# A change to a kernel

A Trainium2 kernel in raw Bass. Each change is traced through the code before it is run; then its result is given, and at the end why.

## The inputs

From the reference program:

~~~python
kernel_name = 'mk_metaformer_d4_conv_nhwc768_r4_90e6b5'
~~~

The reference program's inputs, by name, type and shape:

~~~text
x: float32 [1, 16, 16, 192]
L0_conv_wq: float32 [12, 16, 192]
L0_conv_bq: float32 [12, 16]
L0_conv_wk: float32 [12, 16, 192]
L0_conv_bk: float32 [12, 16]
L0_conv_wv: float32 [12, 16, 192]
L0_conv_bv: float32 [12, 16]
L0_conv_rel_pos_h: float32 [31, 16]
L0_conv_rel_pos_w: float32 [31, 16]
L0_conv_proj_w: float32 [192, 192]
L0_conv_proj_b: float32 [192]
L0_ffn_Wg: float32 [192, 8]
L0_ffn_W1: float32 [8, 192, 768]
L0_ffn_b1: float32 [8, 768]
L0_ffn_W2: float32 [8, 768, 192]
L0_ffn_b2: float32 [8, 192]
L1_conv_qkv_w: float32 [192, 576]
L1_conv_qkv_b: float32 [576]
L1_conv_proj_w: float32 [192, 192]
L1_conv_proj_b: float32 [192]
L1_conv_rel_pos_h: float32 [63, 16]
L1_conv_rel_pos_w: float32 [63, 16]
L1_ffn_Wr: float32 [192, 8]
L1_ffn_br: float32 [8]
L1_ffn_Wfc: float32 [8, 192, 768]
L1_ffn_bfc: float32 [8, 768]
L1_ffn_Wproj: float32 [8, 768, 192]
L1_ffn_bproj: float32 [8, 192]
L2_conv_qkv_w: float32 [192, 576]
L2_conv_qkv_b: float32 [576]
L2_conv_proj_w: float32 [192, 192]
L2_conv_proj_b: float32 [192]
L2_conv_rel_pos_h: float32 [63, 16]
L2_conv_rel_pos_w: float32 [63, 16]
L2_ffn_ln1_w: float32 [192]
L2_ffn_ln2_w: float32 [192]
L2_ffn_c_attn_w: float32 [576, 192]
L2_ffn_c_proj_w: float32 [192, 192]
L2_ffn_w_g: float32 [8, 192]
L2_ffn_c_fc: float32 [8, 192, 768]
L2_ffn_c_proj_e: float32 [8, 768, 192]
L3_conv_gate_w: float32 [8, 192]
L3_conv_w1: float32 [8, 768, 192]
L3_conv_b1: float32 [8, 768]
L3_conv_w2: float32 [8, 192, 768]
L3_conv_b2: float32 [8, 192]
L3_conv_ws1: float32 [768, 192]
L3_conv_bs1: float32 [768]
L3_conv_ws2: float32 [192, 768]
L3_conv_bs2: float32 [192]
L3_ffn_Wg_s: float32 [1, 192, 384]
L3_ffn_Wu_s: float32 [1, 192, 384]
L3_ffn_Wd_s: float32 [1, 384, 192]
L3_ffn_Wg_r: float32 [8, 192, 384]
L3_ffn_Wu_r: float32 [8, 192, 384]
L3_ffn_Wd_r: float32 [8, 384, 192]
L3_ffn_W_router: float32 [192, 8]
L3_ffn_expert_bias: float32 [8]
~~~

## The kernel

This version passes the check below. Parts that the changes do not touch are left out, as marked.

~~~python
from contextlib import ExitStack
import concourse.bass as bass
# ... lines 3 to 8 stand in the diff
AX = mybir.AxisListType
P = 128
SIDE = 16
T = SIDE * SIDE
TT = T // P
C = 192
KC = 2
CH = C // KC
CR = C - P
NH = 12
HD = C // NH
SLOT = 64
# ... lines 21 to 26 left out
E = 8
# ... lines 28 to 32 left out
CONST = {}
# ... lines 34 to 36 left out
    CONST[_name] = slice(_at, _at + _n)
    _at += _n
CONST_W = _at
ATTN = (dict(rel=True, eps=1e-6), dict(rel=True, eps=1e-6), dict(rel=True, eps=1e-6), dict(rel=False, eps=1e-5))
MOE = (
    dict(n=8, act="relu", b=True, rbias=False, over_all=True, cap=False, eps=1e-5),
    dict(n=8, act="gelu_tanh", b=True, rbias=True, over_all=False, cap=False, eps=1e-5),
    dict(n=8, act="gelu", b=False, rbias=False, over_all=False, cap=True, eps=1e-5),
    dict(n=9, act="gelu", b=True, rbias=False, over_all=False, cap=False, eps=1e-6),
    dict(n=9, act="glu", b=False, rbias=True, over_all=False, cap=False, eps=1e-5),
# ... lines 47 to 58 left out
DYN0 = [sum(kinds.count("dynamic") for kinds in GROUP_KINDS[:m]) for m in range(6)]
OPEN = (0, 1, None, 2, 3)
BIAS = (0, 1, None, 2, None)
# ... lines 62 to 67 stand in the diff
LN_OF = {(kind, n): TT * (k + (2 if k >= BLOCKS.index(("attn", 3)) else 1)) for k, (kind, n) in enumerate(BLOCKS)}
def metaformer_kernel(nc, a, out):
    ctx = ExitStack()
    with ctx:
        def sb(name, shape, dt=F32):
            return ctx.enter_context(nc.sbuf_tensor(name, shape, dt))
        def sem(name):
            return ctx.enter_context(nc.semaphore(name))
        x = sb("x", [P, TT, C])
        tln = sb("tln", [P, TT, C])
        stats = {eps: sb(f"stats_{name}", [P, TT, 9]) for name, eps in (("a", 1e-6), ("b", 1e-5))}
        moments = sb("moments", [P, TT, 2])
        minus_half = sb("minus_half", [P, TT])
        rstd = sb("rstd", [P, TT])
        xn = sb("xn", [P, TT, C + 1])
        xT = sb("xT", [P, KC, T])
        consts = sb("consts", [P, CONST_W])
        ident = consts[:, CONST["ident"]]
# ... lines 86 to 123 left out
        xn_hi, xn_lo = sb("xn_hi", [P, TT, 2 * P], F32R), sb("xn_lo", [P, TT, 2 * P], F32R)
# ... lines 125 to 130 left out
        rbias = sb("rbias", [P, 2, TT, E])
# ... lines 132 to 134 left out
        later = sb("later", [P, SLOTS - EARLY])
        many = sb("many", [E, E])
        block_id = sb("block_id", [1, 16])
# ... lines 138 to 148 stand in the diff
        rden = sb("rden", [P, TT])
        place = sb("place", [P, TT, E])
        spot = sb("spot", [P, TT, E])
# ... lines 152 to 156 left out
        over = sb("over", [E, E])
# ... lines 158 to 163 left out
        bank = [ctx.enter_context(nc.psum_tensor(f"bank{i}", [P, 512], F32)) for i in range(8)]
        B_QT0, B_QK, B_REL, B_V = (0, 2), (1, 2), (3, 4, 5, 6), (7, 5, 5, 5)
        B_KT, B_QT_FIRST, B_QT_SECOND, B_QT_REST = (0, 1, 2), 3, (0, 1), 4
# ... lines 167 to 173 stand in the diff
        mw_in = [sem(f"moe_small_in{i}") for i in range(5)]
        w1_in = [sem(f"expert_pair_w1_in{p}") for p in range(4)]
        w2_in = [sem(f"expert_pair_w2_in{p}") for p in range(4)]
# ... lines 177 to 181 left out
        dve_own, minus_half_ready = sem("dve_own"), sem("minus_half_ready")
        pool_ready, warm_ready = sem("pool_constants_ready"), sem("warm_up_operand_ready")
        kst_ready = sem("k_onehots_ready")
        var_ready, rstd_ready, xn_ready = sem("var_ready"), sem("rstd_ready"), sem("xn_ready")
        xT_psum, xT_act, xT_dve = sem("xT_psum"), sem("xT_act"), sem("xT_dve")
# ... lines 187 to 199 left out
        o_psum, o_ready = sem("o_psum"), sem("o_ready")
        proj_psum = sem("proj_psum")
        tables_ready, pad_ready, thirds_ready = sem("slot_tables_ready"), sem("weight_rows_cleared"), sem("lnm_cleared")
# ... lines 203 to 208 stand in the diff
        disp_ready, disp2_ready = sem("static_dispatch_ready"), sem("dynamic_dispatch_ready")
        part2_ready, comb1_ready = sem("dynamic_gate_parts_ready"), sem("dynamic_combine_half_ready")
        comb_ready, comb2_ready = sem("static_combine_ready"), sem("dynamic_combine_ready")
# ... lines 212 to 237 left out
        def split_rows(m):
            return not MOE[m]["b"]
# ... lines 240 to 269 left out
        def _(sp):
            def load_w1(m, p):
                pair, w = slice(2 * p, 2 * p + 2), a[f"M{m}_w1"]
                if m == 2:
                    sp.dma_start(rw1[0:CH, pair, 0:768], w[pair, :, 0:768].rearrange("e p n -> p e n")).then_inc(w1_in[p], 16)
                    sp.dma_start(rw1[CH:P, pair, 0:768], w[pair, 0:P - CH, 768:2 * 768].rearrange("e p n -> p e n")).then_inc(w1_in[p], 16)
                    for b in range(2):
                        at = 768 + b * 384
# ... lines 278 to 315 left out
            def load_small(m):
# ... lines 317 to 322 left out
                if MOE[m]["rbias"]:
                    for t in range(TT):
                        sp.dma_start(rbias[:, m // 4, t], a[f"M{m}_rbias"].partition_broadcast(P)).then_inc(mw_in[m], 16)
            def load_b2(m):
                sp.dma_start(ylast[P - 32:P - 32 + MOE[m]["n"], :], a[f"M{m}_b2"]).then_inc(b2_in, 16)
            sp.dma_start(x[:, :, :], a["x"].rearrange("(t p) c -> p t c", p=P)).then_inc(x_in, 16)
            sp.dma_start(ident, a["consts"][:, CONST["ident"]]).then_inc(ident_in, 16)
            sp.dma_start(wqkv[0:CH, 0], a["A0_wqkv"]).then_inc(wqkv0_in, 16)
            load_attn(0)
            sp.dma_start(consts[:, P:], a["consts"][:, P:]).then_inc(c_in, 16)
            load_small(0)
            for m in (0, 1, 3):
                sp.dma_start(b1[:, BIAS[m], 0:MOE[m]["n"] * CHUNKS], a[f"M{m}_b1"]).then_inc(b1_in, 16)
# ... lines 336 to 417 left out
        def _(pool):
            def ln(n):
                pool.wait_ge(var_ready, TT * (n + 1))
                pool.tensor_tensor(rstd[:, :], moments[:, :, 1], minus_half[:, :], ALU.pow).then_inc(rstd_ready, 1)
# ... lines 422 to 425 left out
            pool.wait_ge(xn_ready, TT)
# ... lines 427 to 434 left out
            for t in range(TT):
                at = CONST["onehot"].start + t * 2 * SIDE
                oh = consts[:, at:at + 2 * SIDE].unsqueeze(1).broadcast_to([P, NH, 2 * SIDE])
                pool.tensor_copy(k_st[:, t, :, HD:HD + 2 * SIDE], oh).then_inc(kst_ready, 1)
                at = CONST["rowhot"].start + t * SIDE
                oh = consts[:, at:at + SIDE].unsqueeze(1).broadcast_to([P, NH, SIDE])
                pool.tensor_copy(q_st[:, t, :, HD + SIDE:HD + 2 * SIDE], oh).then_inc(kst_ready, 1)
            def attn(n):
# ... lines 443 to 450 left out
                if not ATTN[n]["rel"]:
                    pool.wait_ge(qT_psum, 4 * n)
                    pool.memset(q_st[:, :, :, HD:HD + 2 * SIDE], 0.0).then_inc(q_clear, 1)
                for p in range(PAIRS):
# ... lines 455 to 459 left out
                    for h in range(2):
                        pool.tensor_copy(wide[:, h], rinv[:, p % 2, h].unsqueeze(2).broadcast_to([P, TT, 32])).then_inc(rwide_ready, 1)
            def slot_tables():
                for at in range(0, SLOTS - EARLY, CAP):
                    pool.tensor_scalar(later[:, at:at + CAP], consts[:, CONST["places"]], float(32 + at), None, ALU.add)\
                        .then_inc(tables_ready, 1)
                tables = (SLOTS - EARLY) // CAP
                pool.wait_ge(tables_ready, tables)
                pool.tensor_scalar(many[:, :], consts[0:E, CONST["iota"]], 32.0, None, ALU.mult).then_inc(tables_ready, 1)
                for k in range(4):
# ... lines 470 to 476 stand in the diff
                    ends = ((0, C), (C, 2 * P))
                for first, end in ends:
# ... lines 479 to 484 stand in the diff
                    pool.wait_ge(disp_ready, TT * m + t + 1)
                    pool.tensor_tensor(comb[:, t, 0:places].rearrange("p (e c) -> p e c", e=E),
                                       disp[:, t, 0:places].bitcast(F32).rearrange("p (e c) -> p e c", e=E),
                                       gates[:, t, 0:E].unsqueeze(2).broadcast_to([P, E, width(m)]), ALU.mult)\
                        .then_inc(comb_ready, 1)
                if MOE[m]["cap"]:
                    return
                pool.memset(comb[:, :, USED:SLOTS], 0.0).then_inc(tail_ready, 1)
                if MOE[m]["b"]:
                    n = MOE[m]["n"]
                    pool.wait_ge(tail_ready, 2 * OPEN[m] + 1)
                    pool.tensor_copy(comb[:, :, USED:USED + n], gates[:, :, 0:n]).then_inc(tail_ready, 1)
                pool.wait_ge(owner_ready, OPEN[m] + 1)
                _, ids = nc.values_load_multi_w_load_instructions(owner[0:1, 4:8], engines=[mybir.EngineType.Pool], min_val=0, max_val=E - 1)
                n1, n2 = w1_width(m), a[f"M{m}_w2"].shape[2]
                def w1_copy(d):
                    if d:
                        pool.wait_ge(hp_psum, 2 * (GROUP0[m] + SHARED[m] + STATIC_GROUPS + d))
                    else:
                        for p in range(4):
                            pool.wait_ge(w1_in[p], 16 * W1_LOADS[m])
                        pool.wait_ge(b1_row_in, 16 * (OPEN[m] + 1 if MOE[m]["b"] else 3))
# ... lines 507 to 515 left out
                pool.wait_ge(part2_ready, OPEN[m] + 1)
                for t in range(TT):
                    part = comb[:, t, EARLY:USED]
                    pool.tensor_scalar(part, later[:, 0:USED - EARLY], spot1[:, 0, t:t + 1], g21[:, t:t + 1], ALU.is_equal, ALU.mult)\
                        .then_inc(comb1_ready, 1)
                w2_copy(0)
                for d in range(1, 4):
                    w1_copy(d)
# ... lines 524 to 529 stand in the diff
            for kind, n in BLOCKS:
                if kind == "attn":
                    if n == 3:
                        ln(nln)
                        nln += 1
                    if n > 0:
                        ln(nln)
                        nln += 1
                    attn(n)
                else:
                    ln(nln)
                    nln += 1
                    moe(n)
        @block.scalar
        def _(act):
            def x_transposed(k, weight):
                kind, n = BLOCKS[k]
# ... lines 547 to 556 left out
                ins.then_inc(xT_act, 1)
            def attn(n):
                if ATTN[n]["rel"]:
                    for t in range(TT):
                        act.wait_ge(rel_psum, 4 * n + 2 * t + 2)
                        offsets = sides(n) * REL
                        act.activation(relall[:, t, 0:offsets, NH // 2:NH],
                                       bank[B_REL[2 * t + 1]][:, 0:offsets * NH // 2].rearrange("p (r n) -> p r n", n=NH // 2),
                                       ACT.Copy).then_inc(rel_act, 1)
                if n == 0:
                    act.wait_ge(pool_ready, 4)
                    for i in range(4):
                        act.wait_ge(kw_psum, i + 1)
                        act.activation(kw_rows(i, 0), kw_bank(i, HD + SIDE), ACT.Copy).then_inc(kw_act, 1)
# ... lines 571 to 581 left out
                act.activation(qT[:, 0:4, 0:P], bank[B_QT_FIRST][:, :].rearrange("p (a t) -> p a t", a=4), ACT.Copy).then_inc(qT_act, 1)
                act.wait_ge(qT_psum, 4 * n + 2)
                act.activation(qT[:, 0:2, P:T], bank[B_QT_SECOND[0]][:, 0:T].rearrange("p (a t) -> p a t", a=2), ACT.Copy).then_inc(qT_act, 1)
                if n == 0:
                    keys(2)
                def last_queries():
                    act.wait_ge(qT_psum, 4 * n + 4)
                    act.activation(qT[:, 4:6, :].rearrange("p a (t k) -> p t a k", t=TT),
                                   bank[B_QT_REST][:, :].rearrange("p (t a k) -> p t a k", t=TT, a=2), ACT.Copy).then_inc(qT_act, 1)
                def exps(p, *heads):
                    for h in heads or range(2):
                        act.wait_ge(nmax_ready, 2 * (n * PAIRS + p) + h + 1)
                        for t in range(TT):
                            act.activation(probs[:, p % 2, h, t, 0:keys_of(n, t)], scores_bank(p, h)[:, t, 0:keys_of(n, t)], ACT.Exp,
                                           bias=nmax[:, p % 2, h, t:t + 1],
                                           accum_out=rsum[:, p % 3, h, t:t + 1]).then_inc(exp_ready, 1)
                def scales(g):
# ... lines 599 to 601 left out
                    act.activation(rscale[:, (GROUPS * n + g) % 2, :], scales_bank(g), ACT.Copy).then_inc(scale_ready, 1)
                def turned(p):
                    act.wait_ge(pT_psum, n * PAIRS + p + 1)
                    act.activation(pT[:, p % 3, 0].rearrange("p h t -> p (h t)"), bank[B_PT[0]][:, :], ACT.Copy).then_inc(pT_act, 1)
# ... lines 606 to 625 left out
                    act.dma_start(b1_rows[2, E * CHUNKS:], b1T[E * CHUNKS:, 2]).then_inc(b1_out, 16)
            def moe(m):
                cfg = MOE[m]
# ... lines 629 to 635 stand in the diff
                    act.activation(xn_hi[:, :, 0:C + 1], xn[:, :, :], ACT.Copy).then_inc(xn_hi_ready, 1)
                if m == 0:
                    act.wait_ge(b1_out, 32)
                    act.wait_ge(pad_ready, E)
# ... lines 640 to 646 stand in the diff
                        act.wait_ge(hp_psum, 2 * at + 1)
                        if g:
                            act.wait_ge(glu_ready, g)
                        act.activation(silu_g, bank[B_HP[at % 2][0]][:, 0:HB * P], ACT.Silu).then_inc(silu_ready, 1)
                        return
                    for b in range(2):
                        act.wait_ge(hp_psum, 2 * at + b + 1)
                        if at and b:
                            act.wait_ge(hT_psum, 2 * at)
                        act.activation(hplace[:, b * 384:(b + 1) * 384], bank[B_HP[at % 2][b]][:, 0:384], FUNC[cfg["act"]])\
                            .then_inc(hp_ready, 1)
                def turned(g):
                    at = GROUP0[m] + g
                    for b in range(2 if g < sh and not glu else 1):
                        act.wait_ge(hT_psum, 2 * at + b + 1 if not glu else 2 * GROUP0[4] + g + 1)
                        act.activation(hT[:, b * 384:(b + 1) * 384], bank[B_HT[b]][:, 0:384], ACT.Copy).then_inc(hT_act, 1)
                def w1_copy(d):
                    if d:
                        act.wait_ge(hp_psum, 2 * (GROUP0[m] + sh + STATIC_GROUPS + d))
                    else:
                        for p in range(4):
                            act.wait_ge(w1_in[p], 16 * W1_LOADS[m])
                        act.wait_ge(b1_row_in, 16 * (OPEN[m] + 1 if cfg["b"] else 3))
                    act.activation(sw1[:, 0, 0:n1], rw1[:, bass.ds(ids[d], 1), 0:n1].rearrange("p a n -> p (a n)"), ACT.Copy).then_inc(w1c_act, 1)
# ... lines 671 to 682 left out
                if cfg["cap"]:
                    act.activation(xdT[:, 0, 0:slots], bank[B_XD[0]][:, 0:slots], ACT.Copy, scale=lnm[:, 0:1]).then_inc(xd_act, 1)
# ... lines 685 to 690 left out
                act.activation(xdT[:, 0, 0:slots], bank[B_XD[0]][:, 0:slots], ACT.Copy).then_inc(xd_act, 1)
# ... lines 692 to 696 left out
                act.wait_ge(owner_ready, OPEN[m] + 1)
# ... lines 698 to 700 left out
                act.wait_ge(xd2_psum, 2 * OPEN[m] + 1)
                act.activation(xdT[:, 0, EARLY:USED], bank[B_XD[0]][:, 0:USED - EARLY], ACT.Copy).then_inc(xd2_act, 1)
# ... lines 703 to 713 left out
            for k, (kind, n) in enumerate(BLOCKS):
                x_transposed(k, LN_WEIGHT.get((kind, n)))
                if kind == "attn":
                    attn(n)
                else:
                    moe(n)
        @block.tensor
        def _(pe):
            def columns(of, m, t, c):
# ... lines 723 to 729 stand in the diff
                    pe.wait_ge(xn_ready, 2 * n + t + 1)
                    for c in range(KC):
                        at, rows = (c * P, (P, CR + 1)[c]) if moe_next else (c * CH, CH)
                        if BLOCKS[k] == ("moe", 4) and c:
                            pe.matmul(bank[B_LN[t]][CR:P, P:2 * P], xn[:, t, P:C], ident, start=True, stop=True)
# ... lines 735 to 741 stand in the diff
            def attn(n, k):
                if n == 0:
                    pe.wait_ge(wqkv0_in, 16)
                else:
                    pe.wait_ge(aw_in[n], 96 if ATTN[n]["rel"] else 32)
                pe.wait_ge(xT_act, k + 1)
                pe.wait_ge(xT_dve, k + 1)
                if ATTN[n]["rel"]:
# ... lines 750 to 778 left out
                if n == 0:
                    for i in range(4):
                        half, key_rows = i // 2, range(i % 2 * (SIDE // 2), (i % 2 + 1) * (SIDE // 2))
                        for kh in key_rows:
# ... lines 783 to 785 left out
                            for head in range(2):
                                row = head * SLOT + HD + SIDE
                                at = (kh - key_rows[0]) * SIDE
# ... lines 789 to 835 left out
                def scores(p):
# ... lines 837 to 930 left out
            def moe(m, k):
                cfg = MOE[m]
                glu, sh, w = cfg["act"] == "glu", SHARED[m], width(m)
                chunks = HB if glu else CHUNKS
                tail = bank[B_TAIL]
                sums = bank[B_SUM]
                opened = []
                slots = 2 * T if cfg["cap"] else T
                def into_sum(t):
                    opened.append(t)
# ... lines 941 to 964 stand in the diff
                              start=True, stop=True).then_inc(begun_psum, 1)
                def static_tokens():
                    if sh:
                        pe.wait_ge(glu_ready if glu else hp_ready, 1 if glu else 2 * GROUP0[m] + 2)
                    pe.wait_ge(xn_hi_ready, m + 1)
                    for t in range(TT):
                        pe.wait_ge(disp_ready, TT * m + t + 1)
                        for c in range(KC):
                            for q, part in enumerate((xn_hi, xn_lo)):
                                if t == 0 and c == 0 and q == 1:
                                    pe.wait_ge(xn_lo_ready, m + 1)
                                ins = pe.matmul(bank[B_XD[c]][0:rows_of(m, c), 0:slots], columns(part, m, t, c), disp[:, t, 0:slots],
# ... lines 977 to 979 left out
                def dynamic_tokens():
                    pe.wait_ge(glu_ready if glu else hp_ready, sh + 1 if glu else 2 * (GROUP0[m] + sh) + 2)
                    for t in range(TT):
                        pe.wait_ge(disp2_ready, TT * OPEN[m] + t + 1)
# ... lines 984 to 991 left out
                def up(g):
                    at = GROUP0[m] + g
# ... lines 994 to 998 left out
                    elif kind == "static":
                        if r == 0:
                            pe.wait_ge(xd_act, m + 1)
                            if not cfg["cap"]:
                                pe.wait_ge(b1_row_in, 16 * (OPEN[m] + 1 if cfg["b"] else 3))
                        for p in range(r * n // 2, (r + 1) * n // 2):
                            pe.wait_ge(w1_in[p], 16 * W1_LOADS[m])
                    else:
                        d = DYN0[m] + r - STATIC_GROUPS
                        if r == STATIC_GROUPS:
                            pe.wait_ge(xd2_act, OPEN[m] + 1)
                            pe.wait_ge(xd2_dve, OPEN[m] + 1)
                        pe.wait_ge(w1c_act, d + 1)
                        pe.wait_ge(w1c_pool, d + 1)
                        pe.wait_ge(w1c_dve, 2 * (d + 1) - OPEN[m] - (r == ROUTED[m] - 1))
# ... lines 1014 to 1044 left out
                def turn(g):
                    at = GROUP0[m] + g
                    if g >= sh:
                        pe.wait_ge(combT_ready, TT * (ROUTED0[m] + g - sh + 1))
                    for b in range(1 if glu else 2):
                        pe.wait_ge(glu_ready if glu else hp_ready, g + 1 if glu else 2 * at + b + 1)
# ... lines 1051 to 1053 left out
                def down(g):
# ... lines 1055 to 1061 left out
                    else:
# ... lines 1063 to 1065 left out
                        pe.wait_ge(w2c_dve, 2 * (d + 1) - OPEN[m] - (r == ROUTED[m] - 1))
# ... lines 1067 to 1089 left out
                def turn_combine(r):
                    if r == 0:
                        pe.wait_ge(comb_ready, TT * (m + 1))
                    if r == STATIC_GROUPS and not cfg["cap"]:
                        pe.wait_ge(comb2_ready, TT * (OPEN[m] + 1))
                        pe.wait_ge(tail_ready, 2 * OPEN[m] + (2 if cfg["b"] else 1))
                    for t in range(TT):
                        pe.transpose(bank[B_HT[t]][:, CT], comb[:, t, r * P:(r + 1) * P], ident).then_inc(combT_psum, 1)
                def add(r):
                    last = r == ROUTED[m] - 1
                    pe.wait_ge(yp_ready, ROUTED0[m] + r + 1)
                    if last and cfg["b"]:
                        pe.wait_ge(b2_in, 16 * (OPEN[m] + 1))
                    for t in range(TT):
                        tokens = combT[:, r % 2, t * P:(t + 1) * P]
                        if last:
                            pe.matmul(bank[B_LAST[t]][:, 0:C], tokens, (yplace if cfg["cap"] else ylast)[:, :], start=True, stop=True).then_inc(sum_psum, 1)
# ... lines 1107 to 1112 left out
                if sh:
# ... lines 1114 to 1117 left out
                    first_blocks()
                    for g in range(sh):
                        turn(g)
# ... lines 1121 to 1129 stand in the diff
                    up(0)
                    up(1)
                turn_combine(0)
                if not cfg["cap"]:
                    dynamic_tokens()
                for r in range(ROUTED[m]):
# ... lines 1136 to 1138 left out
                    if r:
                        add(r - 1)
                    down(sh + r)
                add(ROUTED[m] - 1)
            pe.wait_ge(warm_ready, 1)
            nln = 0
            for k, (kind, n) in enumerate(BLOCKS):
                if (kind, n) == ("attn", 3):
                    nln += 1
                x_transposed(k, nln)
                nln += 1
                (attn if kind == "attn" else moe)(n, k)
        @block.vector
        def _(dve):
            own = [0]
            def then(ins):
                own[0] += 1
# ... lines 1156 to 1162 stand in the diff
                    then(dve.bn_stats(stats[eps][:, t, 0:6], src[:, t, :]))
                settle()
                for t in range(TT):
                    dve.bn_aggr(moments[:, t, :], stats[eps][:, t, :]).then_inc(var_ready, 1)
# ... lines 1167 to 1172 stand in the diff
                        .then_inc(xn_ready, 1)
            def x_transposed(k, weight):
                kind, n = BLOCKS[k]
                dve.wait_ge(xT_psum, TT * (k + 1))
                if weight is not None:
                    dve.wait_ge(lnm_in, 80)
                    for c in range(KC):
                        rows = rows_of(n, c) if kind == "moe" else CH
                        by = lnm[0:rows, c:c + 1] if kind == "moe" else lnw[:, weight, c:c + 1]
                        ins = dve.tensor_scalar(xT[0:rows, c, P:T], ln_bank(1, rows)[:, c], by, None, ALU.mult)
                else:
                    rows = P if kind == "moe" else CH
                    ins = dve.tensor_copy(xT[0:rows, :, P:T], ln_bank(1, rows))
                ins.then_inc(xT_dve, 1)
            def attn(n):
                src = tln if n == 3 else x
                scale = float(HD) ** -0.5
                heads = "p (h d) -> p h d"
                if ATTN[n]["rel"]:
# ... lines 1192 to 1229 left out
                def keysT(b):
                    dve.wait_ge(kT_psum, 3 * n + b + 1)
                    first = SLOT if n == 0 else 0
# ... lines 1233 to 1296 left out
                def scaled(g):
                    dve.wait_ge(scale_ready, GROUPS * n + g + 1)
                    dve.wait_ge(o_psum, GROUPS * n + g + 1)
                    dve.tensor_tensor(oT[:, g, :], bank[B_O[g]][:, 0:T], rscale[:, (GROUPS * n + g) % 2, :], ALU.mult).then_inc(o_ready, 1)
# ... lines 1301 to 1325 left out
                settle()
                at = []
                for t in range(TT):
                    dve.wait_ge(proj_psum, TT * n + t + 1)
                    then(dve.tensor_tensor((tln if n == 3 else x)[:, t], bank[B_PROJ[t]][:, 0:C], (tln if n == 3 else xb)[:, t], ALU.add))
                    at.append(own[0])
                return at
            def moe(m):
                cfg = MOE[m]
                glu, sh, w, cap = cfg["act"] == "glu", SHARED[m], width(m), cfg["cap"]
# ... lines 1336 to 1368 stand in the diff
                                              1.0, sel[:, :, :], ALU.add, ALU.mult))
                settle()
                for t in range(TT):
                    dve.tensor_tensor(disp[:, t, 0:w * E].rearrange("p (e c) -> p e c", e=E),
                                      consts[:, CONST["places"]][:, 0:w].unsqueeze(1).broadcast_to([P, E, w]),
                                      place[:, t, :].unsqueeze(2).broadcast_to([P, E, w]), ALU.is_equal).then_inc(disp_ready, 1)
# ... lines 1375 to 1381 stand in the diff
                    dve.wait_ge(expl_ready, 2 * (m + 1))
                    then(dve.tensor_tensor(chosen[:, :, :], expl[:, :, :], sel[:, :, :], ALU.mult))
                    settle()
                    then(dve.tensor_reduce(csum[:, :], chosen[:, :, :], AX.X, ALU.add))
                    if cfg["over_all"]:
                        then(dve.tensor_reduce(den[:, :], expl[:, :, :], AX.X, ALU.add))
                    settle()
                    then(dve.reciprocal(rden[:, :], (den if cfg["over_all"] else csum)[:, :]))
                    settle()
                    for t in range(TT):
                        ins = dve.tensor_scalar(gates[:, t, 0:E], chosen[:, t, :], rden[:, t:t + 1], None, ALU.mult)
                        if t == 0:
                            then(ins)
                    ins.then_inc(gates_ready, 1)
                    if not cap:
                        then(dve.scalar_tensor_tensor(g2[:, :], csum[:, :], 1.0, rden[:, :], ALU.subtract, ALU.mult))
                        then(dve.scalar_tensor_tensor(g21[:, :], csum[:, :], 2.0, rden[:, :], ALU.subtract, ALU.mult))
                def static_tokens():
# ... lines 1400 to 1402 left out
                    if cap:
                        dve.tensor_scalar(to, of, lnm[0:rows_of(m, 1), 1:2], None, ALU.mult).then_inc(xd_dve, 1)
                    else:
                        dve.tensor_copy(to, of).then_inc(xd_dve, 1)
                def dynamic_dispatch():
                    dve.wait_ge(begun_psum, OPEN[m] + 1)
# ... lines 1409 to 1414 left out
                    with nc.allow_low_precision(reason="whole numbers up to 7"):
                        dve.tensor_reduce(owner[:, :], begun[:, :, 1:E], AX.X, ALU.add).then_inc(owner_ready, 1)
# ... lines 1417 to 1422 left out
                    dve.tensor_tensor(spot2[:, :], spot1[:, 1], spot1[:, 0], ALU.subtract).then_inc(part2_ready, 1)
# ... lines 1424 to 1426 left out
                    dve.wait_ge(part2_ready, OPEN[m] + 1)
# ... lines 1428 to 1431 left out
                def glu_hidden(g):
# ... lines 1433 to 1436 left out
                    dve.tensor_tensor(hplace[:, 0:HB * P], silu_g, bank[B_HP[(GROUP0[m] + g) % 2][1]][:, 0:HB * P], ALU.mult).then_inc(glu_ready, 1)
                def w1_copy(d, i):
                    if d:
                        dve.wait_ge(hp_psum, 2 * (GROUP0[m] + sh + STATIC_GROUPS + d))
                    else:
                        for p in range(4):
                            dve.wait_ge(w1_in[p], 16 * W1_LOADS[m])
                        dve.wait_ge(b1_row_in, 16 * (OPEN[m] + 1 if cfg["b"] else 3))
# ... lines 1445 to 1463 left out
                def group_out(r):
# ... lines 1465 to 1468 left out
                    if r == ROUTED[m] - 1 and not cap:
                        dve.tensor_copy(ylast[0:P - 32, :], tail[0:P - 32, YP]).then_inc(yp_ready, 1)
                    else:
                        dve.tensor_copy(yplace[:, :], tail[:, YP]).then_inc(yp_ready, 1)
# ... lines 1473 to 1482 left out
                else:
# ... lines 1484 to 1491 left out
                    dve.wait_ge(owner_ready, OPEN[m] + 1)
# ... lines 1493 to 1500 left out
                    dve.wait_ge(xd2_psum, 2 * OPEN[m] + 2)
                    dve.tensor_copy(xdT[0:rows_of(m, 1), 1, EARLY:USED], bank[B_XD[1]][0:rows_of(m, 1), 0:USED - EARLY]).then_inc(xd2_dve, 1)
# ... lines 1503 to 1509 left out
                    for t in range(TT):
                        part = comb[:, t, EARLY:USED]
                        dve.wait_ge(disp2_ready, TT * OPEN[m] + t + 1)
                        dve.wait_ge(comb1_ready, TT * OPEN[m] + t + 1)
# ... lines 1514 to 1533 left out
                for t in range(TT):
                    dve.wait_ge(sum_psum, SUMS_OF * m + 2 + t)
                    ins = dve.tensor_tensor(x[:, t, :], bank[B_LAST[t]][:, 0:C], x[:, t, :], ALU.add)
                    if last:
                        ins.then_inc(acc_done, 1)
                    else:
                        then(ins)
                at = [own[0] - 1, own[0]]
                return at
            dve.memset(warm[:, :], 1.0).then_inc(warm_ready, 1)
            then(dve.memset(xn[:, :, C:], 1.0))
            for eps, part in stats.items():
                then(dve.memset(part[:, :, 6:8], 0.0))
                then(dve.memset(part[:, :, 8:9], C * eps))
            dve.wait_ge(x_in, 16)
            nln, at = 0, None
            for k, (kind, n) in enumerate(BLOCKS):
                if (kind, n) == ("attn", 3):
                    ln(nln, x, 1e-5, tln, src_at=at)
                    nln += 1
# ... lines 1554 to 1562 stand in the diff
def _layout(i):
    import numpy as np
    def rows(w):
# ... lines 1566 to 1573 left out
        both = np.concatenate([th[:REL], tw if n else tw[::-1]], 0).T
# ... lines 1575 to 1591 left out
    bias = [np.concatenate([i[f"L0_conv_b{n}"].reshape(C) for n in "qkv"]), i["L1_conv_qkv_b"], i["L2_conv_qkv_b"]]
# ... lines 1593 to 1649 left out
~~~

## The check

Each version is built for the chip and then run in the instruction-level simulator with its race detector on. The run must end, and the outputs must be finite and agree with the reference within bounds. A version can fail by a data race, a semaphore race, a deadlock, NaN or inf, wrong values, a read of memory that it has not written, or a refusal by the build. The simulator fills memory that was never written with NaN and refuses most reads of bytes that still belong to an earlier tile.

## Change 1, to the kernel above

~~~diff
--- before.py
+++ after.py
@@ -3,6 +3,7 @@
 from concourse import mybir
 F32 = mybir.dt.float32
 F32R = mybir.dt.float32r
+BF16 = mybir.dt.bfloat16
 U32 = mybir.dt.uint32
 ALU = mybir.AluOpType
 ACT = mybir.ActivationFunctionType
@@ -62,6 +63,8 @@
 W1_LOADS = (2, 4, 8, 10, 15)
 STATIC_GROUPS = 2
 SUMS_OF = 1 + TT
+WARM_LN, WARM_ROUTER = 3, 4
+CENTRED = (True, True, True, False, False)
 FUNC = {"relu": ACT.Relu, "gelu_tanh": ACT.Gelu_apprx_tanh, "gelu": ACT.Gelu, "glu": ACT.Silu}
 BLOCKS = (("attn", 0), ("moe", 0), ("attn", 1), ("moe", 1), ("attn", 2), ("attn", 3), ("moe", 2), ("moe", 3), ("moe", 4))
 LN_WEIGHT = {("attn", 3): 0, ("moe", 2): 1}
@@ -138,11 +141,12 @@
         logits = sb("logits", [P, TT, E])
         top8 = sb("top8", [P, TT, 8])
         top_i = sb("top_i", [P, TT, 8], U32)
-        top_f = sb("top_f", [P, TT, 2])
         nmax_l = sb("nmax_l", [P, TT])
         expl = sb("expl", [P, TT, E])
-        first = sb("first", [P, TT, E])
-        sel = sb("sel", [P, TT, E])
+        hits = sb("hits", [P, TT, 2, E])
+        first = hits[:, :, 0]
+        sel = sb("sel", [P, TT, E], BF16)
+        counting = sb("counting", [P, 2, P], BF16)
         chosen = sb("chosen", [P, TT, E])
         den = sb("den", [P, TT])
         csum = sb("csum", [P, TT])
@@ -167,7 +171,7 @@
         B_S, B_PT, B_O, B_PROJ = ((6, 7), (0, 1)), (2, 3), (4, 5, 4), (6, 7)
         B_LN, B_WARM, B_B1T = (7, 6), 0, 5
         B_HP, B_HT, B_TAIL, B_SUM = ((0, 1), (2, 3)), (5, 6), 7, 4
-        B_XD, B_LAST = (0, 1), (2, 3)
+        B_XD, B_LAST, B_COUNT = (0, 1), (2, 3), 5
         YP, CT, RT = slice(0, C), slice(HB * P, 4 * P), C
         x_in, ident_in, c_in, wqkv0_in = sem("x_in"), sem("identity_in"), sem("consts_in"), sem("first_wqkv_in")
         aw_in = [sem(f"attn_weights_in{i}") for i in range(4)]
@@ -203,6 +207,7 @@
         b1T_psum, b1T_ready = sem("b1T_psum"), sem("b1T_ready")
         r_psum, negm_ready, expl_ready = sem("router_psum"), sem("neg_logit_max_ready"), sem("exp_logits_ready")
         sel_ready, pos_psum, gates_ready = sem("selection_ready"), sem("positions_psum"), sem("gates_ready")
+        counting_ready, count_psum = sem("counting_tables_ready"), sem("counts_psum")
         blocks_ready, begun_psum, owner_ready = sem("overflow_blocks_ready"), sem("first_blocks_psum"), sem("block_owners_ready")
         ylast_clear, b2_in, tail_ready = sem("last_rows_cleared"), sem("b2_in"), sem("gate_columns_ready")
         xn_hi_ready, xn_lo_ready = sem("xn_high_ready"), sem("xn_low_ready")
@@ -470,7 +475,7 @@
                     pool.wait_ge(tables_ready, tables + 1 + k)
                     pool.tensor_scalar(block_id[:, 4 * k:4 * k + 4], consts[0:1, CONST["iota"]][:, 0:4], 4.0, float(k), ALU.mult, ALU.add)\
                         .then_inc(tables_ready, 1)
-            def moe(m):
+            def low_halves(m):
                 pool.wait_ge(xn_hi_ready, m + 1)
                 ends = ((0, C + 1),)
                 if split_rows(m):
@@ -479,6 +484,9 @@
                     at = min(first, P)
                     ins = pool.tensor_tensor(xn_lo[:, :, first:end], xn[:, :, at:at + end - first], xn_hi[:, :, first:end].bitcast(F32), ALU.subtract)
                 ins.then_inc(xn_lo_ready, 1)
+            def moe(m):
+                if not CENTRED[m]:
+                    low_halves(m)
                 pool.wait_ge(gates_ready, m + 1)
                 places = width(m) * E
                 for t in range(TT):
@@ -524,6 +532,8 @@
                     if d > 1:
                         w2_copy(d - 1)
                 w2_copy(3)
+            pool.tensor_copy(counting[:, 0], consts[:, CONST["earlier"]]).then_inc(counting_ready, 1)
+            pool.tensor_copy(counting[:, 1], consts[:, CONST["ones"]]).then_inc(counting_ready, 1)
             slot_tables()
             pool.wait_ge(tables_ready, 13)
             nln = 1
@@ -629,7 +639,16 @@
                 glu, sh = cfg["act"] == "glu", SHARED[m]
                 n1, n2 = w1_width(m), a[f"M{m}_w2"].shape[2]
                 act.wait_ge(xn_ready, LN_OF[("moe", m)])
-                if split_rows(m):
+                if CENTRED[m]:
+                    act.wait_ge(rstd_ready, LN_OF[("moe", m)] // TT)
+                    if m == 0:
+                        act.activation(xn_hi[:, :, C:C + 1], xn[:, :, C:], ACT.Copy)
+                    for t in range(TT):
+                        ins = act.activation(xn_hi[:, t, 0:C], xn[:, t, 0:C], ACT.Copy, scale=rstd[:, t:t + 1])
+                        if split_rows(m):
+                            ins = act.activation(xn_hi[:, t, C:], xn[:, t, P:C], ACT.Copy, scale=rstd[:, t:t + 1])
+                    ins.then_inc(xn_hi_ready, 1)
+                elif split_rows(m):
                     act.activation(xn_hi[:, :, 0:C], xn[:, :, 0:C], ACT.Copy)
                     act.activation(xn_hi[:, :, C:], xn[:, :, P:C], ACT.Copy).then_inc(xn_hi_ready, 1)
                 else:
@@ -640,7 +659,8 @@
                     act.dma_start(rw1[CR:CR + 1, :, 768:2 * 768], b1_row(0, 0, E)).then_inc(b1_row_in, 16)
                 act.wait_ge(negm_ready, m + 1)
                 for t in range(TT):
-                    act.activation(expl[:, t, :], logits[:, t, :], ACT.Exp, bias=nmax_l[:, t:t + 1]).then_inc(expl_ready, 1)
+                    act.activation(expl[:, t, :], logits[:, t, :], ACT.Exp, bias=nmax_l[:, t:t + 1],
+                                   scale=rstd[:, t:t + 1] if CENTRED[m] and not cfg["rbias"] else 1.0).then_inc(expl_ready, 1)
                 def hidden(g):
                     at = GROUP0[m] + g
                     if glu:
@@ -723,7 +743,7 @@
                 return of[:, t, c * P:c * P + rows_of(m, c)]
             def x_transposed(k, n):
                 moe_next = BLOCKS[k][0] == "moe"
-                stay_warm(13 if BLOCKS[k] == ("attn", 3) else 5)
+                stay_warm(13 if BLOCKS[k] == ("attn", 3) else 5 if not moe_next or BLOCKS[k][1] > 2 else WARM_LN)
                 if k == 0:
                     pe.wait_ge(ident_in, 16)
                 for t in range(TT):
@@ -735,7 +755,8 @@
                             rows = CR
                         ins = pe.transpose(bank[B_LN[t]][0:rows, c * P:(c + 1) * P], xn[:, t, at:at + rows], ident)
                     ins.then_inc(xT_psum, 1)
-                stay_warm(2 if moe_next else 1)
+                if not moe_next:
+                    stay_warm(1)
             def stay_warm(times, b=B_WARM):
                 for _ in range(times):
                     pe.matmul(bank[b][:, 0:T], warm[:, 0:P], warm[:, :], start=True, stop=True)
@@ -941,24 +962,28 @@
                     return len(opened) == 1
                 def router():
                     pe.wait_ge(mw_in[m], {0: 16, 1: 48, 2: 48, 3: 16, 4: 48}[m])
-                    pe.wait_ge(xT_act, k + 1)
-                    pe.wait_ge(xT_dve, k + 1)
-                    for t in range(TT):
+                    for t in range(TT):
+                        if t == 0:
+                            pe.wait_ge(xT_act, k + 1)
+                        else:
+                            pe.wait_ge(xT_dve, k + 1)
                         for c in range(KC):
                             rows = (P, CR)[c]
                             ins = pe.matmul(tail[:, RT + t * E:RT + (t + 1) * E], xT[0:rows, c, t * P:(t + 1) * P],
                                             wr[0:rows, m, c, :], start=(c == 0), stop=(c == KC - 1))
                     ins.then_inc(r_psum, 1)
                 def positions():
+                    if m == 0:
+                        pe.wait_ge(counting_ready, 2)
                     pe.wait_ge(sel_ready, m + 1)
-                    earlier, ones = consts[:, CONST["earlier"]], consts[:, CONST["ones"]]
+                    earlier, ones = counting[:, 0], counting[:, 1]
                     pe.matmul(tail[:, RT + 16:RT + 16 + E], earlier, sel[:, 0, :], start=True, stop=True)
                     pe.matmul(tail[:, RT + 16 + E:RT + 16 + 2 * E], ones, sel[:, 0, :], start=True, stop=False)
-                    ins = pe.matmul(tail[:, RT + 16 + E:RT + 16 + 2 * E], earlier, sel[:, 1, :], start=False, stop=True)
+                    pe.matmul(tail[:, RT + 16 + E:RT + 16 + 2 * E], earlier, sel[:, 1, :], start=False, stop=True).then_inc(pos_psum, 1)
                     if not cfg["cap"]:
                         for t in range(TT):
-                            ins = pe.matmul(tail[0:E, RT + 32:RT + 33], sel[:, t, :], ones[:, 0:1], start=(t == 0), stop=(t == TT - 1))
-                    ins.then_inc(pos_psum, 1)
+                            ins = pe.matmul(bank[B_COUNT][0:E, 0:1], sel[:, t, :], ones[:, 0:1], start=(t == 0), stop=(t == TT - 1))
+                        ins.then_inc(count_psum, 1)
                 def first_blocks():
                     pe.wait_ge(blocks_ready, OPEN[m] + 1)
                     pe.matmul(tail[:, RT + 40:RT + 40 + E], blocks[:, 0:1].broadcast_to([E, P]), consts[0:E, CONST["earlier"]][:, 0:E],
@@ -1121,9 +1146,9 @@
                         up(sh + g)
                         down(g)
                 else:
-                    stay_warm(5)
+                    stay_warm(WARM_ROUTER)
                     positions()
-                    stay_warm(2)
+                    stay_warm(1)
                     static_tokens()
                     if not cfg["cap"]:
                         first_blocks()
@@ -1156,7 +1181,7 @@
                 ins.then_inc(dve_own, 1)
             def settle():
                 dve.wait_ge(dve_own, own[0])
-            def ln(n, src, eps, dst=xn, src_at=None, first=0, ones_column=None):
+            def ln(n, src, eps, dst=xn, src_at=None, first=0, ones_column=None, centred=False):
                 for t in range(first, TT):
                     if src_at is not None:
                         dve.wait_ge(dve_own, src_at[t])
@@ -1167,6 +1192,11 @@
                 if ones_column is not None:
                     then(dve.memset(xn[:, :, C:], ones_column))
                     settle()
+                if centred:
+                    dve.wait_ge(var_ready, TT * (n + 1))
+                    for t in range(TT):
+                        dve.tensor_scalar(dst[:, t, 0:C], src[:, t, :], moments[:, t, 0:1], None, ALU.subtract).then_inc(xn_ready, 1)
+                    return
                 dve.wait_ge(rstd_ready, n + 1)
                 for t in range(TT):
                     dve.tensor_scalar(dst[:, t, 0:C], src[:, t, :], moments[:, t, 0:1], rstd[:, t:t + 1], ALU.subtract, ALU.mult)\
@@ -1336,33 +1366,49 @@
                 n1, n2 = w1_width(m), a[f"M{m}_w2"].shape[2]
                 iota = consts[:, CONST["iota"]]
                 tail = bank[B_TAIL]
+                def low_halves():
+                    dve.wait_ge(rstd_ready, LN_OF[("moe", m)] // TT)
+                    dve.wait_ge(xn_hi_ready, m + 1)
+                    if m == 0:
+                        then(dve.tensor_tensor(xn_lo[:, :, C:C + 1], xn[:, :, C:], xn_hi[:, :, C:C + 1].bitcast(F32), ALU.subtract))
+                    for t in range(TT):
+                        for first_column, end in ((0, C), (C, 2 * P)) if split_rows(m) else ((0, C),):
+                            at = min(first_column, P)
+                            ins = dve.scalar_tensor_tensor(xn_lo[:, t, first_column:end], xn[:, t, at:at + end - first_column], rstd[:, t:t + 1],
+                                                           xn_hi[:, t, first_column:end].bitcast(F32), ALU.mult, ALU.subtract)
+                            if t < TT - 1 or end < (2 * P if split_rows(m) else C):
+                                then(ins)
+                    ins.then_inc(xn_lo_ready, 1)
+                if CENTRED[m]:
+                    low_halves()
                 dve.wait_ge(r_psum, m + 1)
                 lp = tail[:, RT:RT + TT * E].rearrange("p (t e) -> p t e", t=TT)
+                scores = lp
                 if cfg["rbias"]:
                     dve.wait_ge(mw_in[m], 48)
-                    then(dve.tensor_tensor(logits[:, :, :], lp, rbias[:, m // 4], ALU.add))
-                else:
+                    if CENTRED[m]:
+                        for t in range(TT):
+                            then(dve.scalar_tensor_tensor(logits[:, t, :], lp[:, t, :], rstd[:, t:t + 1], rbias[:, m // 4, t], ALU.mult, ALU.add))
+                    else:
+                        then(dve.tensor_tensor(logits[:, :, :], lp, rbias[:, m // 4], ALU.add))
+                    settle()
+                    scores = logits
+                for t in range(TT):
+                    then(dve.max(top8[:, t, :], scores[:, t, :]))
+                if not cfg["rbias"]:
                     then(dve.tensor_copy(logits[:, :, :], lp))
                 settle()
-                for t in range(TT):
-                    then(dve.max(top8[:, t, :], logits[:, t, :]))
-                settle()
-                dve.tensor_scalar(nmax_l[:, :], top8[:, :, 0], -1.0, None, ALU.mult).then_inc(negm_ready, 1)
+                if CENTRED[m] and not cfg["rbias"]:
+                    dve.scalar_tensor_tensor(nmax_l[:, :], top8[:, :, 0], -1.0, rstd[:, :], ALU.mult, ALU.mult).then_inc(negm_ready, 1)
+                else:
+                    dve.tensor_scalar(nmax_l[:, :], top8[:, :, 0], -1.0, None, ALU.mult).then_inc(negm_ready, 1)
                 for t in range(TT):
                     then(dve.max_index(top_i[:, t, :], top8[:, t, :], logits[:, t, :]))
                 settle()
-                then(dve.tensor_copy(top_f[:, :, :], top_i[:, :, 0:2]))
+                then(dve.tensor_tensor(hits[:, :, :, :], iota.unsqueeze(1).unsqueeze(1).broadcast_to([P, TT, 2, E]),
+                                       top_i[:, :, 0:2].unsqueeze(3).broadcast_to([P, TT, 2, E]), ALU.is_equal))
                 settle()
-                for t in range(TT):
-                    then(dve.tensor_scalar(first[:, t, :], iota, top_f[:, t, 0:1], None, ALU.is_equal))
-                settle()
-                for t in range(TT):
-                    ins = dve.scalar_tensor_tensor(sel[:, t, :], iota, top_f[:, t, 1:2], first[:, t, :], ALU.is_equal, ALU.add)
-                    if t:
-                        ins.then_inc(sel_ready, 1)
-                    else:
-                        then(ins)
-                settle()
+                dve.tensor_tensor(sel[:, :, :], hits[:, :, 0], hits[:, :, 1], ALU.add).then_inc(sel_ready, 1)
                 dve.wait_ge(sel_ready, m + 1)
                 dve.wait_ge(pos_psum, m + 1)
                 then(dve.scalar_tensor_tensor(place[:, :, :], tail[:, RT + 16:RT + 16 + TT * E].rearrange("p (t e) -> p t e", t=TT),
@@ -1375,7 +1421,8 @@
                 def overflow():
                     if m == 0:
                         dve.wait_ge(tables_ready, 13)
-                    then(dve.tensor_scalar(over[:, 1:E], many[:, 1:E], tail[0:E, RT + 32:RT + 33], None, ALU.is_lt))
+                    dve.wait_ge(count_psum, OPEN[m] + 1)
+                    then(dve.tensor_scalar(over[:, 1:E], many[:, 1:E], bank[B_COUNT][0:E, 0:1], None, ALU.is_lt))
                     settle()
                     dve.tensor_reduce(blocks[:, :], over[:, 1:E], AX.X, ALU.add).then_inc(blocks_ready, 1)
                 def gate():
@@ -1554,9 +1601,10 @@
                     dve.wait_ge(xn_ready, 2 * nln)
                     ln(nln, tln, 1e-5)
                 elif (kind, n) == ("moe", 2):
-                    ln(nln, tln, 1e-5, src_at=at)
+                    ln(nln, tln, 1e-5, src_at=at, centred=CENTRED[n])
                 else:
-                    ln(nln, x, (ATTN if kind == "attn" else MOE)[n]["eps"], src_at=at, ones_column=0.0 if (kind, n) == ("moe", 4) else None)
+                    ln(nln, x, (ATTN if kind == "attn" else MOE)[n]["eps"], src_at=at, ones_column=0.0 if (kind, n) == ("moe", 4) else None,
+                       centred=kind == "moe" and CENTRED[n])
                 nln += 1
                 x_transposed(k, LN_WEIGHT.get((kind, n)))
                 at = (attn if kind == "attn" else moe)(n)
~~~

### Trace

1. The diff, hunk by hunk.
 - Adds `BF16`, `WARM_LN`, `WARM_ROUTER` and `CENTRED` (m=0,1,2 true).
 - `top_f` goes. `hits` [P,TT,2,E] holds `first` as a view, `sel` becomes BF16, and `counting` [P,2,P] BF16 is new.
 - `B_COUNT` = bank 5. New semaphores are `counting_ready` and `count_psum`.
 - Pool: `low_halves` runs only when not centred; two copies fill `counting`.
 - ACT: `xn_hi` is scaled by `rstd`; Exp takes `scale=rstd`.
 - PE: fewer `stay_warm` calls; the router waits `xT_act` for t=0 and `xT_dve` for t=1; positions use BF16 tables; counts go to bank 5.
 - DVE: centred `ln`; its own `low_halves`; max read from PSUM; `hits` in one instruction; a `count_psum` wait.

2. Does `rstd_ready` reach the value waited for? ACT and DVE wait `LN_OF[("moe", m)] // TT`.
 - m=0 has k=1, so 4//2 = 2; norms 0 and 1 give 2.
 - m=1 has k=3, so 4; norms 0 to 3 give 4.
 - m=2 has k=6, past attn 3 at index 5, so 16//2 = 8. The norms are attn0, moe0, attn1, moe1, attn2, two for attn3, and moe2, which is 8.
 Pool's `ln` needs only `var_ready`, so no cycle forms.

3. Is `rstd` overwritten while still read? Pool's next write follows `pool.wait_ge(var_ready, TT * (n + 1))`, raised by DVE in the next norm. DVE's own reads come earlier in its queue. ACT's Exp reads are covered by `dve.wait_ge(expl_ready, 2 * (m + 1))`, and ACT's `xn_hi` reads by `dve.wait_ge(xn_hi_ready, m + 1)`. `moments` is likewise safe from an overwrite under Pool's read, since DVE waits `rstd_ready` in `low_halves`, after Pool has read them.

4. Same-engine reads on DVE: the Trainium skill's Vector engine page says program order does not make a read-after-write safe there. The centred `ln` reads `moments` after `dve.wait_ge(var_ready, TT * (n + 1))`, which `bn_aggr` raises. `low_halves` reads `xn`, which DVE wrote with `xn_ready`. Between them DVE waits `xT_psum` at TT*(k+1), which PE raises only after waiting `xn_ready` for each t. That closes the chain.

5. High and low halves.
 - For m=0, ACT copies the ones column to `xn_hi[:, :, C:C+1]`, and each t writes 0:192. DVE writes the low column as 1-1=0. Columns 0 to 192 are therefore filled in both.
 - For m=1 nothing rewrites column 192. `xn_hi` writers in print are only the moe blocks, so 1 and 0 persist.
 - For m=2, `split_rows` holds: 192:256 takes `xn[:, t, 128:192]`, 64 columns each side, so all 256 are filled.
 - For m=3 the uncentred branch rewrites 0:C+1, so the leftovers from m=2 vanish.
 The value is fl(xn·rstd) rounded, and low is xn·rstd minus that rounded value; the sum is the old normalised value.

6. Which instruction raises `xn_lo_ready`? Split: t=1, end=256 fails `t < TT - 1 or end < 2 * P`, so it carries only `xn_lo_ready`. Unsplit: t=1, end=192 likewise. The others go through `then`. One increment per moe: DVE for m=0..2, Pool for m=3,4. Pool's m=3 increment needs `xn_hi_ready` 4, long after m=2 ended, so the wait for 3 is met by one set only.

7. DVE now blocks on ACT before the logits. Does ACT block on DVE first? ACT's `moe` prologue waits `xn_ready` and `rstd_ready`, then writes; `negm_ready` comes later. No cycle.

8. The router splits its waits. t=0 matmuls read `xT[..., 0:P]` and write bank 7. `B_LN` = (7, 6): t=0 landed in bank 7 and t=1 in bank 6. DVE evacuates `ln_bank(1, rows)` into columns P:T. Is ACT's share exactly the t=0 half? Its lines 547 to 556 are left out; DVE's printed half covers t=1 whole, leaving t=0 to ACT. With that, bank 7 is free after `xT_act`, and DVE's concurrent read is on bank 6.

9. Scaling of logits. Router rows are (P, CR), with no ones row, so raw logits are linear and rstd is positive: order is kept.
 - m=0 and 2: exp(rstd·l − rstd·max), with nmax from two multiplies. Correct.
 - m=1: `lp·rstd + rbias[:, 0, t]`, settled before max; Exp scale is 1.0. Correct.
 - m=3 and 4: old arithmetic.
 - `max` reads `lp`, `logits` is a plain copy of `lp`, so `max_index` finds exact matches; `settle()` separates them.
 Shared experts, which would read `xT`, belong to n=9, that is m=3 and 4, uncentred.

10. Is `hits` legal and right? Output [P,2,2,8] gives three free dimensions. Input one is `iota` with steps 0,0,1; input two is `top_i` with steps 8,1,0. Both are in SBUF at partition 0. U32 indices up to 7 convert exactly. `hits[:, :, 0]` and `[:, :, 1]` are the two one-hots; a settle precedes the add. The skill's DVE scalar-operand page names `s3s3d3_tt`, three 3-D patterns, and an operand's partition is dim 0 apart from its element steps; three free steps fit.

11. BF16. `sel` holds 0 or 1, `counting` holds 0 or 1 tables, PSUM is fp32, counts at most 256: exact. Both matmul operands are BF16. `chosen` multiplies fp32 by BF16, which converts on read. `counting` is written by Pool before PE's `counting_ready` 2, only checked at m=0 and never rewritten. Pool read `consts` for `k_st` earlier; its arrival wait lies in left-out lines.

12. Semaphores. `sel_ready` is raised once per moe, and DVE waits it before `place`. `pos_psum` now rides the last `earlier` matmul. `count_psum` rises once for m=0,1,3,4, matching OPEN+1 = 1,2,3,4.

13. Bank 5 conflicts. PE writes counts in bank 5; DVE reads them in `overflow`. Later PE writes to bank 5 are `turn` and `turn_combine`. Each follows `first_blocks()`, which waits `blocks_ready`, raised after DVE's read. In the unshared branch `turn_combine(0)` comes after it too; in the shared branch `first_blocks()` stands before `turn(g)`. Earlier readers of bank 5 (among them those of the attention outputs, the combine transposes and, on ACT, the hidden transposes) finished before the next norm. After `pos_psum`, DVE reads bank 7 while PE writes bank 5: separate banks. `first_blocks` writes bank 7 after `blocks_ready`, which DVE issues behind the `place` read.

14. Removed `top_f` has no printed user left. SBUF growth is about 530 bytes; the total cannot be formed. Fewer `stay_warm` calls only change timing in bank 0.

15. Weighing: no fault followed through. The riskiest access is the count in bank 5, shared with the transposes, closed by `pe.wait_ge(blocks_ready, OPEN[m] + 1)`. What remains is the left-out ACT evacuation and builder rules on the mixed-dtype `hits`. The forecast is that it passes.

Verdict before the run: it passes the check (chance of passing: 83 in 100).

### Result

The version passed the check. It also gave the right result on a Trainium2 chip.

## Why change 1 passed

A near version failed with a data race:

~~~text
PsumBankConflict: PSUM bank conflict (core 0): Activation READ(bank7) and the earlier DVE READ(bank7) both use PSUM bank 7, partitions 0-31, and nothing orders them: the earlier instruction is DVE instruction #80 and engine Activation is only synchronized with DVE instructions through #78.
Prior Instruction I-4923 : DVE MaxIndex out=[dt.uint32@top_i_set+8:[[16, 128], [1, 8]]] in=[dt.float32@top8_set+8:[[16, 128], [1, 8]], dt.float32@bank7_set+200:[[512, 128], [1, 8]]]  update:S[dve_own]++1
[cut]
~~~

From that version to this one:

~~~diff
--- before.py
+++ after.py
@@ -658,8 +658,7 @@
                     act.wait_ge(pad_ready, E)
                     act.dma_start(rw1[CR:CR + 1, :, 768:2 * 768], b1_row(0, 0, E)).then_inc(b1_row_in, 16)
-                scores = logits if cfg["rbias"] else bank[B_TAIL][:, RT:RT + TT * E].rearrange("p (t e) -> p t e", t=TT)
                 act.wait_ge(negm_ready, m + 1)
                 for t in range(TT):
-                    act.activation(expl[:, t, :], scores[:, t, :], ACT.Exp, bias=nmax_l[:, t:t + 1],
+                    act.activation(expl[:, t, :], logits[:, t, :], ACT.Exp, bias=nmax_l[:, t:t + 1],
                                    scale=rstd[:, t:t + 1] if CENTRED[m] and not cfg["rbias"] else 1.0).then_inc(expl_ready, 1)
                 def hidden(g):
@@ -977,5 +976,4 @@
                     if m == 0:
                         pe.wait_ge(counting_ready, 2)
-                    pe.wait_ge(expl_ready, TT * (m + 1))
                     pe.wait_ge(sel_ready, m + 1)
                     earlier, ones = counting[:, 0], counting[:, 1]
@@ -1398,4 +1396,6 @@
                 for t in range(TT):
                     then(dve.max(top8[:, t, :], scores[:, t, :]))
+                if not cfg["rbias"]:
+                    then(dve.tensor_copy(logits[:, :, :], lp))
                 settle()
                 if CENTRED[m] and not cfg["rbias"]:
@@ -1404,5 +1404,5 @@
                     dve.tensor_scalar(nmax_l[:, :], top8[:, :, 0], -1.0, None, ALU.mult).then_inc(negm_ready, 1)
                 for t in range(TT):
-                    then(dve.max_index(top_i[:, t, :], top8[:, t, :], scores[:, t, :]))
+                    then(dve.max_index(top_i[:, t, :], top8[:, t, :], logits[:, t, :]))
                 settle()
                 then(dve.tensor_tensor(hits[:, :, :, :], iota.unsqueeze(1).unsqueeze(1).broadcast_to([P, TT, 2, E]),
~~~

The change was easiest to break at bank 7. In a block without `rbias` the top-8 search now reads the router scores in PSUM through `scores`, and right after it ACT's Exp and DVE's `max_index` use the same scores side by side.

`negm_ready` releases Exp, and DVE issues `max_index` next with nothing to order it against Exp. In the near version, without `rbias`, both read bank 7. The message names the pair: an Activation read and the earlier DVE `MaxIndex`, instruction #80, with Activation synchronized only through #78.

Here `then(dve.tensor_copy(logits[:, :, :], lp))` and the following `settle()` finish before the `nmax_l` instruction raises `negm_ready`. Exp and `max_index` then both read `logits` in SBUF, so only DVE reads the scores in bank 7, and it is done by then. The kernel before this change also copied into `logits` and searched that.

The deciding rule is in the message and on the Trainium skill's PSUM page: two engines on one bank and quadrant at once collide, read against read included. The page measured this on trn2, so the near version would likely be harmed on a chip, though that was not run. The passing version was run on a chip and was right.

The trace in hindsight. The forecast was right, but the deciding risk was only half closed. Step 9 noted the copy, the exact match and the settle. It did not ask who else reads bank 7 after `negm_ready`; step 13 checked PE against DVE only, and step 15 ranked bank 5 riskiest.

Step 5 is false in "so the leftovers from m=2 vanish": at m=3 columns 0 to 192 are rewritten, while 193 to 255 keep the m=2 data.

Step 8 (ACT's half of the evacuation), step 9 (`SHARED`) and step 11 (arrival of `consts`) rested on left-out lines. The run met no fault there or in the mixed-dtype `hits`.

To carry over. When a change lets an instruction read scores straight from PSUM instead of an SBUF copy, list every engine that reads those scores after the next semaphore and check that no two unordered ones touch the same bank and quadrant, reads included.
